# A change to a kernel

A Trainium2 kernel in raw Bass. Each change is traced through the code before it is run; then its result is given, and at the end why.

## The inputs

From the reference program:

~~~python
kernel_name = 'mk_seq_postln_d1_jaxref_r8_310f0e'
~~~

The reference program's inputs, by name, type and shape:

~~~text
L0_attn_x: float32 [16, 512, 128]
L0_attn_Wq: float32 [128, 128]
L0_attn_Wk: float32 [128, 128]
L0_attn_Wv: float32 [128, 128]
L0_attn_Wo: float32 [128, 128]
L0_attn_G1: float32 [128, 8]
L0_attn_G2: float32 [8, 128]
L0_attn_gamma: float32 [128]
L0_attn_beta: float32 [128]
L0_attn_theta: float32 [16, 1, 8]
L0_ffn_router_w: float32 [8, 128]
L0_ffn_rg: float32 [8, 128, 512]
L0_ffn_ru: float32 [8, 128, 512]
L0_ffn_rd: float32 [8, 512, 128]
L0_ffn_sg: float32 [128, 1024]
L0_ffn_su: float32 [128, 1024]
L0_ffn_sd: float32 [1024, 128]
~~~

## The kernel

This version passes the check below. Parts that the changes do not touch are left out, as marked.

~~~python
import concourse.bass as bass
from concourse import mybir
from contextlib import ExitStack
f32 = mybir.dt.float32
f32r = mybir.dt.float32r
bf16 = mybir.dt.bfloat16
i32 = mybir.dt.int32
u32 = mybir.dt.uint32
ALU = mybir.AluOpType
ACT = mybir.ActivationFunctionType
AX = mybir.AxisListType
P = 128
D = 128
B, S = 16, 512
NC = S // P
T = 64
# ... lines 17 to 29 left out
GROUPS = [(0, 4), (4, 4), (8, 2)]
# ... lines 31 to 36 left out
def build(nc, x, wqk, wvg, g1t, g2, wo, gamma, beta, theta, rwt, rg, ru, rd, sg, su, sd, out):
# ... lines 38 to 40 left out
    with ctx:
        def sb(name, shape, dt=f32):
            return ctx.enter_context(nc.sbuf_tensor(name, shape, dt))
        def sem(name):
            return ctx.enter_context(nc.semaphore(name))
# ... lines 46 to 50 left out
        causal = sb("causal", [P, T])
        before = sb("before", [P, P], bf16)
# ... lines 53 to 65 left out
        COARSE, FINE = S // 32, 32
        PARTS = 2 * (COARSE + FINE)
        table = sb("table", [P, 2, S])
# ... lines 69 to 75 left out
        wvg_hi, wvg_lo = we_hi[:, 1, 1, 0:2 * D], we_lo[:, 1, 1, 0:2 * D]
# ... lines 77 to 79 left out
        xhi = xgT_hi[:, 1, 0:2 * S].rearrange("p (i n) -> p i n", i=2)
        xlo = xgT_lo[:, 1, 0:2 * S].rearrange("p (i n) -> p i n", i=2)
        sq = sb("sq", [P, 2, S])
        QT = sb("QT", [P, 2, 2, 2, 2 * P])
        KT = sb("KT", [P, 2, 2, S])
# ... lines 85 to 91 stand in the diff
        shift_by, turns, sines = (steps[:, 2 * PARTS * i:2 * PARTS * (i + 1)].rearrange("p (i a) -> p i a", i=2) for i in range(3))
        angle = steps[:, 6 * PARTS:7 * PARTS]
        oT = sb("oT", [P, 2, S])
        th = sb("th", [P, 2, S])
        wvg_s = th[:, 1, 0:2 * D]
# ... lines 97 to 102 left out
        x1T = sb("x1T", [P, S])
# ... lines 104 to 118 left out
        seen = sb("seen", [P, 8], bf16)
# ... lines 120 to 139 left out
        xg = q_space[:, 0:2 * CT * RW].rearrange("p (e j d) -> p e j d", e=2, j=CT)
        ye = flat(VP)[:, 0:2 * CT * D].rearrange("p (e j d) -> p e j d", e=2, j=CT)
        wraw = flat(QT).rearrange("p (e g n) -> p e g n", e=2, g=2)
        wd = flat(KT)[:, 0:2 * FR].rearrange("p (e f d) -> p e f d", e=2, f=FR // P)
        with nc.sbuf_tensor("hidden_rounded", [P, FS // P, S], f32r) as place:
            hs_hi = place[:]
        he = sb("he", [P, 2, FR // P, S])
        sraw = [flat(he)[:, FS * i:FS * (i + 1)] for i in range(3)]
        hs = flat(he).rearrange("p (f n) -> p f n", n=S)
        hs_lo = [part[:, S * k:S * (k + 1)] for part in (flat(we_hi[:, 0]), flat(we_lo[:, 0]), xgT_hi[:, 0], xgT_lo[:, 0]) for k in (0, 1)]
        ac = q_space[:, 0:NB * NC * P].rearrange("p (i c d) -> p i c d", i=NB, c=NC)
# ... lines 151 to 159 left out
        EB2 = ctx.enter_context(nc.psum_tensor("energy_banks", [P, 2, 512], f32))
        EG2 = ctx.enter_context(nc.psum_tensor("energy_and_gate_banks", [P, 2, 512], f32))
        banks = [ctx.enter_context(nc.psum_tensor(f"bank{i}", [P, 512], f32)) for i in range(4)]
        PB, OB, SBK, GB, UB = banks[0:2], EG2[:, 0], banks[2], EG2[:, 1], banks[3]
        AV2 = EB2[:, :, 4 * T:8 * T]
        EB = [EB2[:, 0], EB2[:, 1], GB, UB]
        ld_w = sem("weights_loaded"); ld_q = sem("wqk_loaded"); ld_g = sem("wv_g1_g2_loaded"); ld_t = sem("theta_loaded"); z_vp = sem("values_cleared"); z_qm = sem("q_by_head_cleared"); ld_x = sem("x_loaded"); c_pool = sem("pool_constants"); c_id = sem("identity")
        c_dve = sem("dve_constants"); c_sin = sem("table_ready"); c_g = sem("g1g2_product"); a_wq = sem("wqk_hi_ready"); v_wq = sem("wqk_lo_ready"); v_ang = sem("angles_ready"); a_g = sem("g1g2_copied"); a_wvg = sem("wvg_hi_ready"); v_wvg = sem("wvg_lo_ready"); a_bf = sem("before_ready"); c_warm = sem("act_table_warm")
# ... lines 168 to 174 left out
        pe_av = sem("attention_out")
# ... lines 176 to 181 left out
        pe_dn = sem("shared_down")
        a_hh = sem("hidden_hi"); v_hl = sem("hidden_lo"); a_dT = sem("down_copied"); pe_dT = sem("down_turned_back")
# ... lines 184 to 189 stand in the diff
        v_x1 = sem("x1_ready"); v_lg = sem("logits_copied"); v_rt = sem("route_steps"); v_M = sem("choices_ready")
        v_gap = sem("gap_ready"); v_slot = sem("slots_ready"); v_pos = sem("positions_read")
# ... lines 192 to 207 left out
        def need(eng, s, value):
            if value > 0:
                eng.wait_ge(s, value)
# ... lines 211 to 227 left out
        def q_by_head(eng, par, g2, h, loaded):
            rows = slice(16 * h, 16 * h + 16)
            eng.dma_start(QM[rows, g2, h % 2].rearrange("p t c n -> p (t c n)"),
                          QT[rows, par, g2].rearrange("p t n -> p (t n)")).then_inc(loaded, 16)
# ... lines 232 to 248 left out
            return 8 * b + ((-1, 1) if b == B - 1 else (-1, 3))[k]
        def normed_by_act(b):
# ... lines 251 to 256 stand in the diff
            return within(f, 3, DIRECT + 2)
        def no_ffn(b):
            return DIRECT + 2 <= b < B
        def input_bank(n):
            return (UB if n == 1 else PB[0])[:]
        def position_bank(b):
            if no_ffn(b):
                return (UB[:] if b < B - 1 else PB[1])[:, 0:8 * NC]
# ... lines 265 to 285 left out
        def _(sp):
# ... lines 287 to 290 left out
            for dst, src in [(g1t_s, g1t), (g2_s, g2), (wvg_s[:, 0:D], wvg)]:
                sp.dma_start(dst, src).then_inc(ld_g, 16)
            for dst, src in [(bet[:], beta.rearrange("(o d) -> o d", o=1).broadcast_to([P, D])), (wo_s[:], wo), (rwt_s[:], rwt),
                             (gam[:], gamma.rearrange("(o d) -> o d", o=1).broadcast_to([P, D]))]:
                sp.dma_start(dst, src).then_inc(ld_w, 16)
# ... lines 296 to 304 left out
                sp.dma_start(wraw[:, par, 1], ru[e]).then_inc(e_ld, 16)
                sp.dma_start(wd[:, par], rd[e].rearrange("(f p) d -> p f d", p=P)).then_inc(e_ld, 16)
# ... lines 307 to 313 stand in the diff
                    need(sp, g_xb, b + 1)
                    sp.dma_start(xin[:, par], x_v[b + 2]).then_inc(ld_x, 16)
# ... lines 316 to 325 left out
                def double(f, fp, i):
                    need(sp, a_silu, 4 * f + 2 * i + 2)
                    need(sp, pe_av, 4 * (f - 1))
# ... lines 329 to 332 left out
                    for g2 in (0, 1):
                        rows = sq[P // 2 * g2:P // 2 * (g2 + 1), i]
                        for t2 in (0, 1):
                            if i == 0:
                                sp.dma_start(QT[t2::2, fp, :, g2], rows.rearrange("p (t n) -> p t n", t=2)).then_inc(once_ld[0], 16)
                            else:
                                sp.dma_start(KT[t2::2, fp, g2], rows).then_inc(once_ld[1], 16)
# ... lines 340 to 350 left out
                if within(b, -1, 14):
                    if b == -1:
                        sp.wait_ge(z_qm, 1)
                    need(sp, v_qk, 4 * b + 6)
                    for g2 in (0, 1):
# ... lines 356 to 361 stand in the diff
                    load_weights(0, 0)
                    keep_sum(SPARE, DIRECT)
# ... lines 364 to 413 left out
        def _(gp):
# ... lines 415 to 437 left out
            for n, rows in ((13, slice(0, T)), (14, slice(T, P))):
                gp.wait_ge(c_pool, n)
                g.affine_select(out=causal[rows], in_=causal[rows], compare_op=ALU.is_ge, fill=0.0, base=0,
                                pattern=[[1, T]], channel_multiplier=-1).then_inc(c_pool, 1)
# ... lines 442 to 444 left out
            for n, rows in ((16, slice(0, T)), (17, slice(T, P))):
                hm = headmask[rows].rearrange("p t (h j) -> p t h j", h=4)
# ... lines 447 to 449 left out
            for n, rows in ((18, slice(0, T)), (19, slice(T, P))):
                hm = headmask[rows].rearrange("p t (h j) -> p t h j", h=4)
# ... lines 452 to 455 left out
            g.iota(x1[:, 0, :, D], [[1, NC]], base=-2 * S, channel_multiplier=NC,
                   allow_small_or_imprecise_dtypes=True).then_inc(c_pool, 1)
            g.iota(x1[:, 1, :, D], [[1, NC]], base=-S, channel_multiplier=NC,
# ... lines 459 to 463 left out
            g.tensor_tensor(by_copy(wqk_lo), raw_by_copy, by_copy(wqk_hi.bitcast(f32)), ALU.subtract).then_inc(v_wq, 1)
# ... lines 465 to 472 stand in the diff
                for h in range(4, 8):
# ... lines 474 to 479 stand in the diff
                    need(gp, v_ve, 2 * n - 1)
# ... lines 481 to 484 left out
                def split_shared(i):
# ... lines 486 to 488 left out
                    g.tensor_tensor(lo, sraw[i], hi.bitcast(f32), ALU.subtract).then_inc(s_w, 1)
# ... lines 490 to 494 left out
                def dispatch(n, js):
# ... lines 496 to 500 left out
                    for j in js:
                        if n == B - 1 and j == 4:
                            first_rstd(B)
                        g.indirect_dma_start(out=xg_d, out_offset=bass.IndirectOffsetOnAxis(ap=slot[:, n % 2, j:j + 1], axis=0),
                                             in_=x1[:, n % 2, j % NC, :], in_offset=None, bounds_check=SLOTS - 1,
# ... lines 506 to 511 stand in the diff
                    need(gp, pe_E, 8 * b + 2)
# ... lines 513 to 515 left out
                    need(gp, pe_av, 4 * b + 1)
                    fill(4 * b - 3)
                    first_rstd(b)
                    need(gp, pe_av, 4 * b + 2)
                    fill(4 * b - 2)
                    need(gp, pe_av, 4 * b + 3)
                    fill(4 * b - 1)
                if 3 <= b < DIRECT + 2:
                    q = shared_turn(b)
                    need(gp, pe_av, 4 * b + 1)
# ... lines 526 to 528 left out
                    need(gp, pe_av, 4 * b + 2)
# ... lines 530 to 535 left out
                    need(gp, pe_av, 4 * b + 3)
# ... lines 537 to 541 left out
                elif b == DIRECT + 2:
                    need(gp, pe_av, 4 * b + 1)
# ... lines 544 to 547 left out
                    need(gp, pe_av, 4 * b + 2)
# ... lines 549 to 551 left out
                    need(gp, pe_av, 4 * b + 3)
# ... lines 553 to 608 left out
            def split(k, kp):
                for i in (0, 1):
# ... lines 611 to 613 left out
                    g.tensor_tensor(we_lo[:, kp, i], wraw[:, kp, i], we_hi[:, kp, i].bitcast(f32),
                                    ALU.subtract).then_inc(e_w, 1)
# ... lines 616 to 618 left out
            def step(e, par):
# ... lines 620 to 623 left out
                for n, (t0, cnt) in enumerate(GROUPS):
                    need(gp, e_y, 3 * e + n + 1)
                    for t in range(t0, t0 + cnt):
                        g.indirect_dma_start(out=sum_d, out_offset=bass.IndirectOffsetOnAxis(ap=goal_i[:, par, t:t + 1], axis=0),
# ... lines 628 to 640 left out
        def _(act):
            a = nc.scalar
            act.dma_start(theta_s[1::2], theta.rearrange("(h t d) i -> t h d i", t=2, d=HD)[1]).then_inc(ld_t, 16)
            act.wait_ge(c_pool, 1)
# ... lines 645 to 651 stand in the diff
            def silu(f, par, i):
                if projected_once(f):
# ... lines 654 to 656 left out
                    a.activation(sq[:, i], PB[i][:], ACT.Silu).then_inc(a_silu, 2)
# ... lines 658 to 664 left out
                a.activation(sq[:, i % 2], PB[i % 2][:], ACT.Silu).then_inc(a_silu, 1)
            def copy_out(b, c, par):
                need(act, pe_av, 4 * b + c + 1)
                need(act, pe_wo, b - 1)
                a.activation(oT[:, par, P * c:P * (c + 1)].rearrange("p (s n) -> p s n", s=2), AV2[:, :, T * c:T * (c + 1)],
                             ACT.Copy).then_inc(a_out, 1)
# ... lines 671 to 679 stand in the diff
                a.activation(dst, src, ACT.Tanh, scale=0.5).then_inc(a_th, 1)
            def shared_silu(b, f, q=None):
# ... lines 682 to 687 left out
            def hidden_hi(b, f, q=None):
                q = shared_turn(b) if q is None else q
                if q is not None:
# ... lines 691 to 694 left out
                    a.activation(hs_hi[:, f], sf[:, n % SF], ACT.Copy).then_inc(a_hh, 1)
            def copy_down(q):
                need(act, pe_dn, q + 1)
                need(act, pe_dT, q)
                a.activation(down_T(q), UB[:], ACT.Copy).then_inc(a_dT, 1)
# ... lines 700 to 711 left out
            def step(b, par):
                f, fp = b + 1, 1 - par
                front, core = within(b, -1, 14), within(b, 0, B - 1)
                def input_hi(n=f):
                    need(act, pe_xT, n + 1)
                    need(act, pe_vg, 2 * n)
                    a.activation(xhi[:, 0], input_bank(n), ACT.Copy).then_inc(a_xhi, 1)
                def rows_turned():
                    need(act, pe_x1T, b - 1)
                    a.activation(x1T[:], PB[1][:], ACT.Copy).then_inc(a_x1T, 1)
                def rows_hi():
                    need(act, a_x1T, b - 1)
                    a.activation(xhi[:, 1], x1T[:], ACT.Copy).then_inc(a_x1h, 1)
                def keys_by_token():
                    for i in (0, 1):
                        need(act, pe_kt, 2 * f + i + 1)
                        need(act, pe_S, NS * (f - 1))
                        a.activation(Kt[:, fp, 2 * i:2 * i + 2], PB[i][:].rearrange("p (c n) -> p c n", c=2),
                                     ACT.Copy).then_inc(a_kt, 1)
                def opening():
                    input_hi()
                    clear(q_space[:, 0:16 * P], 16 * P).then_inc(z_qm, 1)
                    act.wait_ge(v_ang, 1)
                    a.activation(sines[:], sines[:], ACT.Sin).then_inc(c_sin, 1)
                    act.wait_ge(ld_g, 3 * 16)
# ... lines 737 to 757 stand in the diff
                    copy_out(b, 0, par)
                    if b > 0:
                        silu(f, fp, 1)
                    silu(f, fp, 2)
                    copy_out(b, 1, par)
                    silu(f, fp, 3)
# ... lines 764 to 770 stand in the diff
                    keys_by_token()
                def with_feed_forward():
                    if b == 2:
                        input_hi()
# ... lines 775 to 780 stand in the diff
                        if shared_turn(b - 1) is not None:
# ... lines 782 to 787 stand in the diff
                    copy_out(b, 0, par)
                    shared_silu(b, 0)
# ... lines 790 to 812 left out
                def with_spare_pairs():
                    s0, s1 = spare_turn(b, 0), spare_turn(b, 1)
# ... lines 815 to 823 stand in the diff
                    silu(f, fp, 0)
                    if b == DIRECT + 2:
# ... lines 826 to 853 left out
                    second_choice(b, par)
                    if b == DIRECT + 2:
# ... lines 856 to 861 stand in the diff
                    copy_out(b, 0, par)
                    shared_silu(b, s1, SPARE)
# ... lines 864 to 870 left out
                elif b < 2:
                    first_blocks()
                elif b < DIRECT + 2:
                    with_feed_forward()
                elif b < B - 1:
                    with_spare_pairs()
                else:
                    last_block()
# ... lines 879 to 887 stand in the diff
                need(act, pe_gt, n + 1)
# ... lines 889 to 891 left out
                a.activation(sf[:, f % 2], (GB[:], EB2[:, 0])[f % 2], ACT.Silu).then_inc(a_sf, 1)
# ... lines 893 to 896 left out
            a.activation(xhi[:, 1], OB[:], ACT.Copy).then_inc(a_x1h, 1)
# ... lines 898 to 900 left out
            a.activation(x1T[:], PB[1][:], ACT.Copy).then_inc(a_x1T, 1)
# ... lines 902 to 907 left out
            a.activation(x1T[:], PB[1][:], ACT.Copy).then_inc(a_x1T, 1)
            act.wait_ge(pe_again, 2)
            act.wait_ge(pe_up, 8 * AGAIN)
            a.activation(xhi[:, 1], OB[:], ACT.Copy).then_inc(a_x1h, 1)
# ... lines 912 to 914 left out
            def split_late(r, n):
                need(act, m_x1T, n)
                a.activation(x1T[:], PB[1][:], ACT.Copy).then_inc(m_a, 1)
                need(act, m_a, n)
                need(act, pe_up, 8 * r)
                a.activation(xhi[:, 1], x1T[:], ACT.Copy).then_inc(a_x1h, 1)
            def step(e, par):
                def split(k, kp, groups):
                    for i in groups:
# ... lines 924 to 927 left out
                        a.activation(xgT_hi[:, kp, P * t0:P * (t0 + n)], PB[(3 * kp + i) % 2][:, 0:P * n],
                                     ACT.Copy).then_inc(e_hi, 1)
# ... lines 930 to 950 left out
            def group(g):
# ... lines 952 to 958 left out
                def shared_silu(f):
                    need(act, pe_gt, 8 * r + f + 1)
                    need(act, v_h, 8 * r + f - 1)
                    a.activation(sf[:, f % 2], (GB[:], EB2[:, 0])[f % 2], ACT.Silu).then_inc(a_sf, 1)
# ... lines 963 to 982 left out
        def _(dve):
# ... lines 984 to 986 left out
            def link(ins):
                n_c[0] += 1
                ins.then_inc(c_dve, 1)
# ... lines 990 to 1010 left out
            v.tensor_tensor(xlo[:, 0], PB[0][:], xhi[:, 0].bitcast(f32), ALU.subtract).then_inc(v_xlo, 1)
# ... lines 1012 to 1035 left out
            def mask(b, par, c):
                if within(b, 0, B - 1):
                    need(dve, pe_av, 4 * b + c - 1)
                    for i in (0, 1):
                        need(dve, pe_E, 8 * b + 2 * c + i + 1)
                        v.tensor_tensor(EM[:, c % 2, i].rearrange("p (r h) n -> p r h n", r=2),
                                        (EG2, EB2)[i][:, :, 0:4 * T].rearrange("p r (h n) -> p r h n", h=4),
                                        causal[:].unsqueeze(1).unsqueeze(1).broadcast_to([P, 2, 4, T]), ALU.mult).then_inc(v_mask, 1)
# ... lines 1044 to 1049 left out
            def shared_add(q, rows, bank=UB):
# ... lines 1051 to 1057 left out
                v.tensor_tensor(xs[:, q % 2], rows, bank[:].rearrange("p (c d) -> p c d", c=NC), ALU.add).then_inc(v_xs, 1)
# ... lines 1059 to 1065 left out
            def hidden_lo(b, f, q=None):
                q = shared_turn(b) if q is None else q
                if q is not None:
                    n = 8 * q + f
                    need(dve, a_hh, n + 1)
                    v.tensor_tensor(hs_lo[f], sf[:, n % SF], hs_hi[:, f].bitcast(f32), ALU.subtract).then_inc(v_hl, 1)
            def moments(src, dst, n, s_bn, s_ag):
                for c in range(NC):
                    v.bn_stats(st[:, c], src[:, c]).then_inc(s_bn, 1)
# ... lines 1075 to 1078 left out
            def scale_x1(b, buf):
# ... lines 1080 to 1082 left out
                for c in range(0 if normed_by_act(b) else NC):
                    v.tensor_scalar(x1[:, buf, c, 0:D], s1[:, c], mv2[:, c, 0:1], rr[:, buf, 0, c:c + 1],
                                    ALU.subtract, ALU.mult).then_inc(v_x1, 1)
                v.tensor_scalar(x1[:, buf, :, D], x1[:, buf, :, D], 2.0 * S, None, ALU.add).then_inc(v_tok, 1)
# ... lines 1087 to 1130 left out
            def copy_logits(b):
                need(dve, pe_lg, b - 1)
                v.tensor_copy(lg[:].rearrange("p c e -> p (c e)"), PB[1][:, 0:8 * NC]).then_inc(v_lg, 1)
# ... lines 1134 to 1141 left out
            def choices(b, par):
                R = 9 * (b - 2)
                v.tensor_tensor(gap[:], m8[:, :, 0], m8[:, :, 1], ALU.subtract).then_inc(v_rt, 1)
# ... lines 1145 to 1172 left out
            def step(b, par):
# ... lines 1174 to 1176 left out
                def input_lo(n=f):
                    need(dve, a_xhi, n + 1)
                    need(dve, pe_vg, 2 * n)
                    v.tensor_tensor(xlo[:, 0], input_bank(n), xhi[:, 0].bitcast(f32), ALU.subtract).then_inc(v_xlo, 1)
                def rows_of_block_lo():
                    need(dve, a_x1h, b - 1)
                    v.tensor_tensor(xlo[:, 1], x1T[:], xhi[:, 1].bitcast(f32), ALU.subtract).then_inc(v_x1l, 1)
# ... lines 1184 to 1385 left out
            def spread_hidden(r, f):
# ... lines 1387 to 1391 left out
                v.tensor_tensor(hs[:, f], sf[:, f % 2], (UB[:], EB2[:, 1])[f % 2], ALU.mult).then_inc(v_h, 1)
            def rows_lo(r):
                need(dve, a_x1h, r + 1)
                v.tensor_tensor(xlo[:, 1], OB[:], xhi[:, 1].bitcast(f32), ALU.subtract).then_inc(v_x1l, 1)
# ... lines 1396 to 1429 left out
            def split_late(n, r):
                need(dve, a_x1h, r + 1)
                v.tensor_tensor(xlo[:, 1], x1T[:], xhi[:, 1].bitcast(f32), ALU.subtract).then_inc(v_x1l, 1)
            def step(e, par):
# ... lines 1434 to 1446 left out
                def split(k, kp, groups):
                    for i in groups:
# ... lines 1449 to 1452 left out
                        cols = slice(P * t0, P * (t0 + n))
                        v.tensor_tensor(xgT_lo[:, kp, cols], PB[(3 * kp + i) % 2][:, 0:P * n],
                                        xgT_hi[:, kp, cols].bitcast(f32), ALU.subtract).then_inc(e_lo, 1)
# ... lines 1456 to 1466 left out
                def rows(n):
# ... lines 1468 to 1490 left out
            def group(g):
# ... lines 1492 to 1510 left out
                def hidden(f):
# ... lines 1512 to 1516 left out
                    v.tensor_tensor(hs[:, f], sf[:, f % 2], (UB[:], EB2[:, 1])[f % 2], ALU.mult).then_inc(v_h, 1)
# ... lines 1518 to 1574 left out
        def _(pe):
# ... lines 1576 to 1581 left out
            def project(f, i):
# ... lines 1583 to 1598 left out
                elif i == 2:
# ... lines 1600 to 1604 left out
                cols = slice(P * i, P * (i + 1))
                if once:
                    cols = slice(2 * P * i, 2 * P * (i + 1), 2)
                    three(PB[bank][:], wqk_hi[:, cols], wqk_lo[:, cols], xhi[:, 0], xlo[:, 0]).then_inc(pe_qk, 2)
                    return
                three(PB[bank][:], wqk_hi[:, cols], wqk_lo[:, cols], xhi[:, 0], xlo[:, 0]).then_inc(pe_qk, 1)
            def down_by_column(q, parts):
                for f in parts:
# ... lines 1613 to 1617 left out
                    ins = t.matmul(UB[:], sd_lo[:, f], hs_hi[:, f], start=False, stop=(f == 7))
                    if f == 7:
                        ins.then_inc(pe_dn, 1)
            def down_back(q, bank):
                need(pe, a_dT, q + 1)
                for c in range(NC):
                    ins = t.transpose(bank[:, P * c:P * (c + 1)], down_T(q)[:, P * c:P * (c + 1)], ident[:])
                ins.then_inc(pe_dT, 1)
            def from_states(b, par, c):
# ... lines 1627 to 1629 left out
                cols = slice(T * c, T * (c + 1))
                for crossed in (1, 0):
                    for s in (0, 1):
                        k, j = 2 * c + s, (s + crossed) % 2
                        rows = slice(T * j, T * j + T)
                        for half in (0, 1):
                            if k > 0:
                                o = T * half + 32 * j
                                ins = t.matmul(AV2[o:o + 32, s, cols], SM[rows, k - 1, 32 * half:32 * half + 32],
                                               QT[rows, par, c // 2, half, P * (c % 2) + T * s:P * (c % 2) + T * (s + 1)],
                                               start=True, stop=False)
                    if crossed:
# ... lines 1642 to 1656 stand in the diff
                front, core = within(b, -1, 14), within(b, 0, B - 1)
                back, route = within(b, 1, B), within(b, 2, B + 1)
                def energies(c):
# ... lines 1660 to 1663 left out
                        if b == 0:
                            need(pe, g_q0[c // 2], P // 2)
# ... lines 1666 to 1677 stand in the diff
                                    ins.then_inc(pe_E, 1)
                def state(c, i):
# ... lines 1680 to 1682 left out
                    if k == 0:
                        need(pe, a_kt, 2 * b + 2)
                        need(pe, a_v, 4 * b + 4)
# ... lines 1686 to 1688 left out
                    tok = slice(T * i, T * (i + 1))
                    for half in (0, 1):
                        for j in range(4):
                            ins = t.matmul(SBK[32 * j:32 * j + 32, 32 * half:32 * half + 32],
                                           Kt[tok, par, c, P * half + 32 * j:P * half + 32 * j + 32],
                                           v_rows(par, c, half, j // 2, tok), start=(k == 0 and half == 0), stop=True,
                                           skip_group_check=True)
                    ins.then_inc(pe_S, 1)
                def shared_gate(f, q=None):
                    q = shared_turn(b) if q is None else q
                    n = 8 * q + f
                    ff = slice(P * f, P * (f + 1))
# ... lines 1701 to 1706 left out
                    elif f in (0, 1, 3, 6):
# ... lines 1708 to 1710 left out
                def shared_up(f, q=None):
                    q = shared_turn(b) if q is None else q
                    n = 8 * q + f
                    ff = slice(P * f, P * (f + 1))
# ... lines 1715 to 1723 left out
                def states_and_out(c):
                    if c > 0 and core:
                        from_states(b, par, c - 1)
                    elif c == 0 and back:
# ... lines 1728 to 1734 left out
                    elif c == 0 and back:
# ... lines 1736 to 1740 left out
                def input_turned(n=f):
# ... lines 1742 to 1744 left out
                    for c in range(NC):
                        ins = t.transpose(input_bank(n)[:, P * c:P * (c + 1)], xin[:, n % 2, c], ident[:])
                    ins.then_inc(pe_xT, 1)
                def values_projected(i):
                    need(pe, a_silu, 4 * f + 4 if projected_once(f) else 4 * f + 3 + i)
# ... lines 1750 to 1756 stand in the diff
                    ins.then_inc(pe_vg, 1)
                def keys_turned():
                    need(pe, v_qk, 4 * f + 4)
                    for i in (0, 1):
                        need(pe, a_v, 4 * f + 2 * i + 2)
                        need(pe, a_th, 2 * f + i + 1)
                        for c in (0, 1):
                            for half in (0, 1):
                                ins = t.transpose(PB[i][:, 256 * c + P * half:256 * c + P * half + P],
                                                  KT[:, fp, half, P * (2 * i + c):P * (2 * i + c + 1)], ident[:])
                        ins.then_inc(pe_kt, 1)
                def opening():
                    input_turned()
                    pe.wait_ge(ld_g, 3 * 16)
                    t.matmul(PB[1][:, 0:D], g1t_s, g2_s, start=True, stop=True).then_inc(c_g, 1)
# ... lines 1772 to 1923 left out
            def turn_x1(b, par):
# ... lines 1925 to 1931 left out
                for c in range(NC):
                    ins = t.transpose(PB[1][:, P * c:P * (c + 1)], x1[:, par, c, 0:D], ident[:])
                ins.then_inc(pe_x1T, 1)
            def project_out(b):
# ... lines 1936 to 1940 left out
                for c in range(NC):
                    ins = t.matmul(PB[0][:, P * c:P * (c + 1)], oT[:, (b - 1) % 2, P * c:P * (c + 1)], wo_s[:],
                                   start=True, stop=True)
                ins.then_inc(pe_wo, 1)
            def logits(b):
                need(pe, a_x1T, b - 1)
                need(pe, a_silu, 4 * last(b + 1) + (0 if shared_turn(b) is not None else 2))
                for c in range(NC):
                    ins = t.matmul(PB[1][:, 8 * c:8 * c + 8], x1T[:, P * c:P * (c + 1)], rwt_s[:], start=True, stop=True)
                ins.then_inc(pe_lg, 1)
# ... lines 1951 to 1965 left out
            def three_r(dst, tok):
                t.matmul(dst, xhi[:, 0, tok], wvg_hi, start=True, stop=False)
# ... lines 1968 to 1975 stand in the diff
                ff = slice(P * f, P * (f + 1))
# ... lines 1977 to 1982 left out
                three((GB[:], EB2[:, 0])[f % 2], ws_hi[:, 0, ff], ws_lo[:, 0, ff], xhi[:, 1], xlo[:, 1]).then_inc(pe_gt, 1)
# ... lines 1984 to 1989 left out
                three((UB[:], EB2[:, 1])[f % 2], ws_hi[:, 1, ff], ws_lo[:, 1, ff], xhi[:, 1], xlo[:, 1]).then_inc(pe_up, 1)
            def spread_down(r, cs):
                need(pe, v_h, 8 * r + 7)
                need(pe, sd_ld, 16)
                for c in cs:
                    for f in range(8):
                        if c == 0 and f == 7:
                            need(pe, v_h, 8 * (r + 1))
                        ins = t.matmul(UB[:, P * c:P * (c + 1)], hs[:, f, P * c:P * (c + 1)], sd_s[:, f],
                                       start=(f == 0), stop=(f == 7))
                if NC - 1 in cs:
                    ins.then_inc(pe_dn, 1)
            def turn_again(k, rows):
                need(pe, a_x1h, RELOADED + k)
                need(pe, v_x1l, RELOADED + k)
                for c in range(NC):
                    ins = t.transpose(OB[:, P * c:P * (c + 1)], rows[:, c, 0:D], ident[:])
                ins.then_inc(pe_again, 1)
# ... lines 2008 to 2034 left out
            def turn_late(n):
                need(pe, m_x1[1 - n % 2], 16 * ((n + 1) // 2 + 1))
                for c in range(NC):
                    ins = t.transpose(PB[1][:, P * c:P * (c + 1)], x1t[:, 1 - n % 2, c], ident[:])
                ins.then_inc(m_x1T, 1)
            def step(e, par):
                def turn_rows(k, kp, groups):
                    need(pe, e_ldx, 16 * (k + 1))
                    for i in groups:
# ... lines 2044 to 2046 left out
                        for c in range(n):
                            ins = t.transpose(PB[bank][:, P * c:P * (c + 1)], xg[:, kp, t0 + c, 0:D], ident[:])
                        ins.then_inc(e_xT, 1)
                def gate_up(n):
                    cols = slice(P * GROUPS[n][0], P * (GROUPS[n][0] + GROUPS[n][1]))
# ... lines 2052 to 2055 left out
                    for f in range(4):
                        need(pe, e_h, 12 * e + 4 * n + f - 1)
                        ff = slice(P * f, P * (f + 1))
                        for gu in (0, 1):
                            if e == 0 and n == 0 and f == 1 and gu == 1:
                                pe.wait_ge(v_xs, EARLY)
                            three(EB[2 * gu + f % 2][:, 0:w], we_hi[:, par, gu, ff], we_lo[:, par, gu, ff],
                                  xgT_hi[:, par, cols], xgT_lo[:, par, cols]).then_inc((e_gt, e_gu)[gu], 1)
                def down(n):
# ... lines 2065 to 2067 left out
                    for c in range(GROUPS[n][1]):
                        for f in range(4):
                            ins = t.matmul((OB, SBK)[hp][:, P * c:P * (c + 1)], he[:, hp, f, P * c:P * (c + 1)],
                                           wd[:, par, f], start=(f == 0), stop=(f == 3))
                    ins.then_inc(e_dn, 1)
# ... lines 2073 to 2091 left out
            def group(g):
# ... lines 2093 to 2097 left out
                for f in range(8):
# ... lines 2099 to 2101 left out
                    three((GB[:], EB2[:, 0])[f % 2], ws_hi[:, 0, ff], ws_lo[:, 0, ff], xhi[:, 1], xlo[:, 1]).then_inc(pe_gt, 1)
# ... lines 2103 to 2105 left out
                    three((UB[:], EB2[:, 1])[f % 2], ws_hi[:, 1, ff], ws_lo[:, 1, ff], xhi[:, 1], xlo[:, 1]).then_inc(pe_up, 1)
# ... lines 2107 to 2109 left out
                for c in range(NC):
                    bank = GB if g == LATE - 1 and c > 1 else UB
                    for f in range(8):
                        if c == 0 and f == 7:
                            need(pe, v_h, 8 * (r + 1))
                        ins = t.matmul(bank[:, P * c:P * (c + 1)], hs[:, f, P * c:P * (c + 1)], sd_s[:, f],
                                       start=(f == 0), stop=(f == 7))
                    if g == LATE - 1 and c == 1:
                        ins.then_inc(m_half, 1)
                ins.then_inc(pe_dn, 1)
# ... lines 2120 to 2143 left out
~~~

## The check

Each version is built for the chip and then run in the instruction-level simulator with its race detector on. The run must end, and the outputs must be finite and agree with the reference within bounds. A version can fail by a data race, a semaphore race, a deadlock, NaN or inf, wrong values, a read of memory that it has not written, or a refusal by the build. The simulator fills memory that was never written with NaN and refuses most reads of bytes that still belong to an earlier tile. The race detector takes semaphore waits and drains, with what follows from them, as order. Queue order serves between TensorE's matmuls and transposes, except in the row-tile case below; on another engine it does not order a compute instruction's write after an earlier compute instruction's read, whatever the distance. It also counts as data races, when nothing orders them, two engines on one PSUM bank and 32-partition quadrant, reads included; two matmuls from different row tiles of one tiling mode into one bank and quadrant; and two Pool instructions in which different Q7 cores both read or both write the same 16 partitions, the cores being counted from each operand's start partition. A wait on an engine's compute instruction covers its earlier compute instructions. Most reads of SBUF or PSUM bytes last written under another tensor's name are refused, padding included.

## Change 1, to the kernel above

~~~diff
--- before.py
+++ after.py
@@ -85,7 +85,9 @@
         q_space = sb("QM", [P, 8 * S])
         QM = q_space[:, 0:4 * S].rearrange("p (g h t c n) -> p g h t c n", g=2, t=2, c=2, h=2)
         Kt = sb("Kt", [P, 2, NC, 256])
-        VP = sb("VP", [P, 2, NC, 512])
+        VP = sb("VP", [P, 2, 2, NC, 256])
+        VN = q_space[:, 4 * S:6 * S].rearrange("p (b c n) -> p b c n", b=2, c=NC)
+        VS = q_space[:, 6 * S:8 * S].rearrange("p (c n) -> p c n", c=NC)
         EM = sb("EM", [P, 2, 2, 8, T])
         SM = sb("SM", [P, NS, 128])
         steps = SM[:].rearrange("p k n -> p (k n)")
@@ -184,6 +186,7 @@
         a_x1h = sem("x1hi_ready"); v_x1l = sem("x1lo_ready"); a_sf = sem("shared_silu"); v_h = sem("shared_hidden"); v_xs = sem("shared_added")
         pe_pos = sem("positions")
         a_xhi = sem("xhi_ready"); a_silu = sem("silu_ready"); a_v = sem("v_ready"); a_th = sem("gate_ready")
+        a_vs = sem("values_staged"); g_vp = sem("values_by_pair"); vp_in = sem("values_moved"); z_vs = sem("staging_cleared")
         a_kt = sem("kt_ready"); a_out = sem("out_copied"); a_x1T = sem("x1T_ready"); a_tw = sem("route_tanh")
         v_xlo = sem("xlo_ready"); v_qk = sem("qk_turned"); v_mask = sem("energies_masked"); v_S = sem("state_masked")
         v_y = sem("gated"); v_bn = sem("stats"); v_ag = sem("moments"); v_lm = sem("means_negated"); v_ve = sem("variance_eps"); v_ln = sem("ln_steps")
@@ -251,6 +254,16 @@
             return shared_turn(b) is not None
         def normed_before(b):
             return min(max(b - 2, 0), DIRECT)
+        def by_pair(v, rows, upper, t2=None):
+            w = v[rows]
+            steps = [[40, 4]] if not upper else [[40, 2]]
+            return bass.AP(tensor=w.tensor, offset=w.offset + (16 + 48 * t2 if upper else 0), ap=[list(w.ap[0]), [128, 2 * NC], *steps, [1, 8]])
+        def heads(par, rows, upper, t2=None):
+            w = VN[rows, par]
+            steps = [[48, 2]] if not upper else []
+            return bass.AP(tensor=w.tensor, offset=w.offset + (16 + 16 * t2 if upper else 0), ap=[list(w.ap[0]), [64, 2 * NC], *steps, [1, 16]])
+        def groups_swapped(w):
+            return w[:, 0:D].rearrange("p (t j n) -> p j t n", t=2, j=2)
         def by_copy(w):
             return w.rearrange("p (h d t) -> p h t d", t=2, d=HD)
         def projected_once(f):
@@ -307,7 +320,15 @@
             def load_rows(e, par):
                 sp.dma_start(xg[:, par], xg_r[e]).then_inc(e_ldx, 16)
             xg_r = xg_d.rearrange("(e p j) d -> e p j d", e=E, p=P)
+            def move_values(b, par):
+                need(sp, a_vs, 3 * (b + 1))
+                need(sp, pe_av, 4 * (b - 1))
+                need(sp, z_vp, min(b, 1) + 1)
+                sp.dma_start(VP[T:P, par, 0], VS[0:T]).then_inc(vp_in, 16)
+                sp.dma_start(VP[0:T, par, 1], VS[T:P]).then_inc(vp_in, 16)
             def step(b, par):
+                if 0 < b < B:
+                    move_values(b, par)
                 if within(b, 0, 13):
                     need(sp, ld_x, 16 * (b + 2))
                     need(sp, pe_xT, b + 1)
@@ -356,6 +377,8 @@
                         need(sp, pe_E, 8 * b + 4 * g2 + 4)
                         for h in range(4 if b == -1 else 8):
                             q_by_head(sp, 1 - par, g2, h, g_qm[g2])
+                        if b == -1 and g2 == 0:
+                            move_values(0, 0)
                 if b == B:
                     sp.wait_ge(pe_av, 4 * B)
                     sp.dma_start(sd_s, sd.rearrange("(f p) d -> p f d", p=P)).then_inc(sd_ld, 16)
@@ -465,8 +488,10 @@
             g.memset(empty[:], 0.0).then_inc(c_pool, 1)
             gp.wait_ge(c_pool, 24)
             g.memset(empty[:].rearrange("p (j w) -> p j w", w=RW)[:, :, D:D + 1], NOWHERE).then_inc(c_pool, 1)
-            gp.wait_ge(a_wvg, 1)
-            g.tensor_tensor(wvg_lo, wvg_s, wvg_hi.bitcast(f32), ALU.subtract).then_inc(v_wvg, 1)
+            gp.wait_ge(a_wvg, 2)
+            g.tensor_tensor(wvg_lo[:, 0:D].rearrange("p (j t n) -> p j t n", j=2, t=2), groups_swapped(wvg_s),
+                            wvg_hi[:, 0:D].bitcast(f32).rearrange("p (j t n) -> p j t n", j=2, t=2), ALU.subtract).then_inc(v_wvg, 1)
+            g.tensor_tensor(wvg_lo[:, D:2 * D], wvg_s[:, D:2 * D], wvg_hi[:, D:2 * D].bitcast(f32), ALU.subtract).then_inc(v_wvg, 1)
             gp.wait_ge(z_qm, 1)
             gp.wait_ge(v_qk, 2)
             for g2 in (0, 1):
@@ -474,6 +499,13 @@
                     q_by_head(gp, 0, g2, h, g_q0[g2])
             xg_r = xg_d.rearrange("(e p j) d -> e p (j d)", e=E, p=P)
             gp.wait_ge(ld_w, 4 * 16)
+            def pair_values(b, par):
+                need(gp, a_v, 4 * b + 4)
+                need(gp, pe_av, 4 * (b - 1))
+                need(gp, z_vp, min(b, 1) + 1)
+                g.tensor_copy(by_pair(VP[:, par, 0], slice(0, T), 0), heads(par, slice(0, T), 0)).then_inc(g_vp, 1)
+                for t2 in (0, 1):
+                    g.tensor_copy(by_pair(VP[:, par, 1], slice(T, P), 1, t2), heads(par, slice(T, P), 1, t2)).then_inc(g_vp, 1)
             def step(b, par):
                 f = b + 1
                 def first_rstd(n):
@@ -506,6 +538,10 @@
                                              oob_is_err=False).then_inc(g_sc[n % 2], 16)
                 def fill(e):
                     gp.dma_start(xg_r[e], empty[:]).then_inc(g_fill, 16)
+                if b == -1:
+                    pair_values(0, 0)
+                elif 0 < b < B:
+                    pair_values(b, par)
                 if b in (1, 2):
                     gp.wait_ge(c_pool, 25)
                     gp.wait_ge(g_qm[1], loads_of_q(b))
@@ -645,7 +681,7 @@
             a.activation(warm[:], zeros[:, 0:1], ACT.Silu).then_inc(c_warm, 1)
             def clear(t, count):
                 return a.activation(t.rearrange("p (a n) -> p a n", n=P), zeros[:].unsqueeze(1).broadcast_to([P, count // P, P]), ACT.Copy)
-            clear(VP[:, 0].rearrange("p c n -> p (c n)"), 4 * 512).then_inc(z_vp, 1)
+            clear(VP[:, 0].rearrange("p s c n -> p (s c n)"), 4 * 512).then_inc(z_vp, 1)
             act.wait_ge(ld_q, 16)
             hi_by_copy, raw_by_copy = by_copy(wqk_hi), sq[:, 0].rearrange("p (h t d) -> p h t d", t=2, d=HD)
             a.activation(hi_by_copy, raw_by_copy, ACT.Copy).then_inc(a_wq, 1)
@@ -671,9 +707,7 @@
             def values(f, par, i):
                 need(act, pe_vg, 2 * f + i + 1)
                 need(act, pe_av, 4 * (f - 1))
-                for c in (0, 1):
-                    src = PB[i][:, 256 * c:256 * c + D].rearrange("p (j i d) -> p j i d", j=4, i=4)
-                    a.activation(vp_view(par, 2 * i + c), src, ACT.Copy).then_inc(a_v, 1)
+                a.activation(VN[:, par, 2 * i:2 * i + 2], PB[i][:].rearrange("p (c n) -> p c n", c=2)[:, :, 0:D], ACT.Copy).then_inc(a_v, 2)
                 need(act, v_y, f - 1)
                 src = PB[i][:].rearrange("p (c n) -> p c n", c=2)[:, :, D:2 * D]
                 dst = th[:, par].rearrange("p (c n) -> p c n", c=NC)[:, 2 * i:2 * i + 2]
@@ -737,21 +771,24 @@
                     act.wait_ge(c_g, 1)
                     a.activation(wvg_s[:, D:2 * D], PB[1][:, 0:D], ACT.Copy).then_inc(a_g, 1)
                     act.wait_ge(a_g, 1)
-                    a.activation(wvg_hi, wvg_s, ACT.Copy).then_inc(a_wvg, 1)
+                    a.activation(wvg_hi[:, 0:D].rearrange("p (j t n) -> p j t n", j=2, t=2), groups_swapped(wvg_s), ACT.Copy).then_inc(a_wvg, 1)
+                    a.activation(wvg_hi[:, D:2 * D], wvg_s[:, D:2 * D], ACT.Copy).then_inc(a_wvg, 1)
+                    clear(q_space[:, 6 * S:8 * S], 2 * S).then_inc(z_vs, 1)
                     for i in range(4):
                         silu(f, fp, i)
-                    act.wait_ge(z_vp, 1)
                     values(f, fp, 0)
                     values(f, fp, 1)
+                    stage_values(f, fp)
                     input_hi(1)
                     keys_by_token()
                 def first_blocks():
                     if b > 0:
                         input_hi()
                     else:
-                        clear(VP[:, 1].rearrange("p c n -> p (c n)"), 4 * 512).then_inc(z_vp, 1)
+                        clear(VP[:, 1].rearrange("p s c n -> p (s c n)"), 4 * 512).then_inc(z_vp, 1)
                     if b > 0:
                         copy_out(b - 1, 3, 1 - par)
+                        stage_values(b, par)
                     silu(f, fp, 0)
                     if b == 0:
                         silu(f, fp, 1)
@@ -764,7 +801,6 @@
                     if b == 0:
                         act.wait_ge(c_pool, 25)
                         a.activation(before[:], before_f, ACT.Copy).then_inc(a_bf, 1)
-                        act.wait_ge(z_vp, 2)
                     values(f, fp, 0)
                     values(f, fp, 1)
                     copy_out(b, 2, par)
@@ -775,6 +811,7 @@
                     copy_out(b - 1, 3, 1 - par)
                     if b > 2:
                         scaled(b - 1, par)
+                        stage_values(b, par)
                         input_hi()
                         rows_turned()
                         rows_hi()
@@ -782,6 +819,7 @@
                             copy_down(shared_turn(b - 1))
                         silu(f, fp, 0)
                     else:
+                        stage_values(b, par)
                         silu(f, fp, 0)
                         rows_turned()
                         rows_hi()
@@ -815,9 +853,11 @@
                     if b == DIRECT + 2:
                         copy_out(b - 1, 3, 1 - par)
                         scaled(b - 1, par)
+                        stage_values(b, par)
                         input_hi()
                         copy_down(shared_turn(b - 1))
                     else:
+                        stage_values(b, par)
                         input_hi()
                         copy_out(b - 1, 3, 1 - par)
                         shared_silu(b, s0, SPARE)
@@ -856,6 +896,7 @@
                         hidden_hi(b, s1, SPARE)
                 def last_block():
                     s0, s1 = spare_turn(b, 0), spare_turn(b, 1)
+                    stage_values(b, par)
                     shared_silu(b, s0, SPARE)
                     copy_out(b - 1, 3, 1 - par)
                     hidden_hi(b, s0, SPARE)
@@ -879,9 +920,14 @@
             def second_choice(b, par):
                 need(act, v_gap, b - 1)
                 a.activation(x1[:, par, :, D + 2], gapr[:], ACT.Tanh, scale=0.5).then_inc(a_tw, 1)
-            def vp_view(par, c):
-                v = VP[:, par, c]
-                return bass.AP(tensor=v.tensor, offset=v.offset, ap=[list(v.ap[0]), [128, 4], [40, 4], [1, 8]])
+            def stage_values(b, par):
+                need(act, a_v, 4 * b + 4)
+                need(act, vp_in, 32 * b)
+                if b == 0:
+                    act.wait_ge(z_vs, 1)
+                a.activation(by_pair(VS, slice(T, P), 0), heads(par, slice(T, P), 0), ACT.Copy).then_inc(a_vs, 1)
+                for t2 in (0, 1):
+                    a.activation(by_pair(VS, slice(0, T), 1, t2), heads(par, slice(0, T), 1, t2), ACT.Copy).then_inc(a_vs, 1)
             stage1(act, step)
             def spread_silu(r, f):
                 n = 8 * r + f
@@ -1642,15 +1688,16 @@
                         ins.then_inc(pe_sm, 1)
             def attend(b, par, c):
                 need(pe, pe_sm, 4 * b + c + 1)
+                need(pe, g_vp, 3 * (b + 1))
+                need(pe, vp_in, 32 * (b + 1))
                 cols = slice(T * c, T * (c + 1))
-                for i in range(4):
+                for g in (0, 1):
                     for s in (0, 1):
-                        keys = slice(T * s, T * (s + 1))
-                        for j in range(4):
-                            h = 4 * j + i
-                            ins = t.matmul(AV2[32 * j:32 * j + 32, s, cols], VP[keys, par, c, 32 * h:32 * h + 32],
-                                           EM[keys, c % 2, h % 8 // 4, h % 4 // 2 * 4 + h // 8 * 2 + h % 2],
-                                           start=(2 * c + s == 0 and i == 0), stop=(i == 3))
+                        for j in (0, 1):
+                            for t2 in (0, 1):
+                                o, pair = T * t2 + 32 * j, 32 * (4 * j + 2 * t2 + g)
+                                ins = t.matmul(AV2[o:o + 32, s, cols], VP[:, par, s, c, pair:pair + 32], EM[:, c % 2, j, 4 * t2 + 2 * s + g],
+                                               start=(2 * c + s == 0 and g == 0), stop=(g == 1))
                 ins.then_inc(pe_av, 1)
             def step(b, par):
                 f, fp = b + 1, 1 - par
@@ -1666,12 +1713,12 @@
                     need(pe, v_mask, 8 * b + 2 * c)
                     need(pe, a_out, 4 * b + c)
                     need(pe, a_sf, gates_before(b, c))
-                    for t2 in (0, 1):
-                        for s in (0, 1):
-                            tok = slice(T * s, T * (s + 1))
+                    for s in (0, 1):
+                        tok = slice(T * s, T * (s + 1))
+                        for t2 in (0, 1):
                             for r in range(4):
-                                rows = slice(32 * r, 32 * r + 32)
-                                ins = t.matmul((EG2, EB2)[r // 2][T * s:T * (s + 1), r % 2, 2 * T * t2:2 * T * (t2 + 1)],
+                                rows, o = slice(32 * r, 32 * r + 32), T * ((r + t2) % 2)
+                                ins = t.matmul((EG2, EB2)[r // 2][o:o + T, t2, 2 * T * s:2 * T * (s + 1)],
                                                KT[rows, par, t2, P * c + T * s:P * c + T * (s + 1)],
                                                QM[rows, c // 2, :, t2, c % 2, tok], start=True, stop=True)
                                 if t2 == 1 and s == 1 and r % 2 == 1:
@@ -1750,7 +1797,7 @@
                     if projected_once(f):
                         need(pe, v_y, f - 1)
                     if f == 0:
-                        pe.wait_ge(v_wvg, 1)
+                        pe.wait_ge(v_wvg, 2)
                     for c in (0, 1):
                         tok = slice(P * (2 * i + c), P * (2 * i + c + 1))
                         ins = three_r(PB[i][:, 256 * c:256 * c + 256], tok)
@@ -1968,8 +2015,7 @@
                 t.matmul(dst, xhi[:, 0, tok], wvg_lo, start=False, stop=False)
                 return t.matmul(dst, xlo[:, 0, tok], wvg_hi, start=False, stop=True)
             def v_rows(par, c, half, j, tok):
-                v = VP[tok, par, c]
-                return bass.AP(tensor=v.tensor, offset=v.offset + 256 * half + 128 * j, ap=[list(v.ap[0]), [40, 4], [1, 8]])
+                return VN[tok, par, c, T * j + 32 * half:T * j + 32 * half + 32]
             stage1(pe, step)
             def spread_pair(r, f):
                 n = 8 * r + f
~~~

### Trace

1. The hunks, in order.
- `VP` becomes `[P, 2, 2, NC, 256]`, the same bytes. `VN` is `q_space` columns 2048..3071, `VS` 3072..4095, both under the name "QM".
- New semaphores `a_vs`, `g_vp`, `vp_in`, `z_vs`.
- Pattern helpers `by_pair`, `heads`, `groups_swapped`.
- SP: `move_values`, two DMAs `VS` to `VP`.
- Pool: `wvg_lo` in two parts; `pair_values`, three copies `VN` to `VP`.
- ACT: `values` writes `VN` with `a_v` +2; `wvg_hi` in two parts; `VS` cleared; `stage_values`; two `z_vp` waits removed.
- PE: `attend` contracts 128 rows; energies change banks; `v_wvg` wait 2; `v_rows` reads `VN`.

2. Do the energy matmuls put two row tiles into one bank and quadrant? `rows = slice(32 * r, 32 * r + 32)` makes each r a 32-row tile. The old output `(EG2, EB2)[r // 2][T * s:T * (s + 1), r % 2, ...]` gave r = 0, 1, 2, 3 the banks EG2[0], EG2[1], EB2[0], EB2[1]: one bank per row tile. The new output is `[o:o + T, t2, 2 * T * s:...]` with `o = T * ((r + t2) % 2)`. For s = 0:
- t2=0: r=0 EG2[0] partitions 0-63; r=1 EG2[0] 64-127; r=2 EB2[0] 0-63; r=3 EB2[0] 64-127.
- t2=1: r=0 EG2[1] 64-127; r=1 EG2[1] 0-63; r=2 EB2[1] 64-127; r=3 EB2[1] 0-63.
s = 1 repeats this at columns 128..255. Each bank half keeps one row tile, so the energies do not collide among themselves.

3. Their neighbours on PE. `AV2 = EB2[:, :, 256:512]` shares both EB2 banks. The matmuls of `from_states` use `rows = slice(T * j, T * j + T)`, 64-row tiles, with output at `o = T * half + 32 * j`: quadrants 0 and 2 always take j = 0, quadrants 1 and 3 take j = 1. These lines are unchanged and of another tiling mode than the energies. The new `attend` matmuls use all 128 rows and follow `need(pe, pe_sm, 4 * b + c + 1)`. Their output `o = T * t2 + 32 * j` matches the quadrant map of `from_states`. Energies write columns 0..255 with `start=True` in the same banks as before and wait `a_out >= 4b + c`. No new row-tile conflict shows.

4. Accumulation in `attend`. For c = 0, s = 0, g = 0 four matmuls with `start=True` cover quadrants 0, 2, 1, 3 of bank 0, one each; g = 1 adds. For other chunks `from_states` opens each quadrant with `start=True`, and both g add. The Trainium skill, PSUM — Partial Sum Buffer, states that a first matmul clears only the quadrants it writes, so the four groups stay independent.

5. Bounds and counts of the patterns. `by_pair` lower: largest offset 128·7 + 40·3 + 7 = 1023, below 1024; 256 elements. `heads` lower: 64·7 + 48 + 15 = 511, below 512; 8·2·16 = 256 elements. Upper, t2 = 1: destination 64 + 896 + 40 + 7 = 1007, source 32 + 448 + 15 = 495; 128 elements each. Counts agree, but dimensions differ, (8,4,8) against (8,2,16) and (8,2,8) against (8,16). Whether the builder accepts that, the Trainium skill does not say.

6. Placement. Per 128-column group j the lower copy writes offsets 0, 40, 80, 120 from source 0, 8, 48, 56. The upper writes 16, 56 (source 16, 24) and 64, 104 (source 32, 40). Block index 2·t2 + g, width 32: block 0 gets lower slot 0 and upper slot 2; block 1 lower slot 1, upper slot 3; block 2 upper slot 0, lower slot 2; block 3 upper slot 1, lower slot 3. `groups_swapped` puts column groups in (j, t) order, so source 0..31 is t = 0 and 32..63 is t = 1. Block t2=0, g=0 holds heads 0 and 2 of the group in slots 0 and 2; block t2=1, g=0 holds head 0 in the upper form and head 2 in the lower. Energies for t2 = 0: even r at partitions 0-63, odd r above; for t2 = 1 reversed, agreeing with that crossing. `EM[..., j, 4*t2 + 2*s + g]` is bank t2, columns 128·s + 64·g, tile j = r // 2. `VP[0:T, par, 0]` and `VP[T:P, par, 0]` both hold tokens 0..63, and s = 1 holds tokens 64..127 in both halves. `v_rows` at `T*j + 32*half` picks group (j, t = half), the old heads 8·half + 4·j. `causal` was built for both halves. The fill of `QM` by head parity is unchanged.

7. First reads. `VN` is read only at columns `values` wrote: all 128 per chunk. The `VS` DMA reads all 1024 columns; `clear(q_space[:, 6 * S:8 * S], 2 * S)` writes them under "QM", and `stage_values(0)` waits `z_vs`; SP's `a_vs >= 3` covers it. `VP` gaps come from the clears; SP and Pool wait `z_vp` 1 at b = 0 and 2 afterwards, replacing the removed ACT waits.

8. Counts. `a_vs` = 3(b+1), `g_vp` = 3(b+1), `vp_in` = 32(b+1) after block b; each ACT branch calls `stage_values` once, block 0 in `opening`. `a_v` remains 4 per block. Can `vp_in >= 32(b+1)` be met by block b+1's DMAs? `move_values(b+1)` needs `a_vs >= 3(b+2)`, and `stage_values(b+1)` first waits `vp_in >= 32(b+1)`. That chain keeps one pair in flight and also orders the `VS` rewrite after its DMA read.

9. Rewrite of `VN[:, par]` by `values(f)`. Earlier readers belong to block f−2. It waits `pe_av >= 4(f−1)`, the last `attend` of f−2, which waited `g_vp` (Pool's reads) and `vp_in` (following `a_vs`, ACT's reads); PE's `state` reads were covered by that wait before. `VP[par]` rewrites wait `pe_av >= 4(b−1)` on both SP and Pool.

10. Pool cores. Copy one reads and writes from partition 0 over 0..63; the two upper copies start at 64 on both operands, so the same cores touch the same partitions. Against the first copy the partitions are disjoint. Both parities use identical starts.

11. Deadlock. At b = 1 `stage_values(1)` needs `a_v >= 8`, issued in step 0, and `vp_in >= 32` from `move_values(0, 0)`, which needs ACT's opening stage; that needs `values(0)`, hence `v_wvg` 2 from Pool, issued before Pool's `v_qk` wait. SP's move at step b precedes its Q loads for b+1; `stage_values(b)` sits behind `copy_out(b−1, 3)` and `scaled(b−1)`, which depend on block b−1. For b ≥ 1 Pool's `pair_values(b)` needs only earlier-step work. The waits in `scaled` are left out.

12. Later aliases. `xg` and `ac` overlay `VN` under the same name; `ye` overlays `VP`. `pe_av >= 4B` covers all block-15 staging through `g_vp` and `vp_in`. The first uses of `ac` are left out.

13. Weighing. No printed line shows a fault. The open points are the mismatched pattern dimensions and the unseen use of `ac`. The riskiest new access is the `VS` rewrite against its DMA, closed by `need(act, vp_in, 32 * b)`. The forecast is a pass.

Verdict before the run: it passes the check (chance of passing: 62 in 100).

### Result

The version failed with a data race.

~~~text
RaceCondition: Serialization hazard (Pool instruction with Q7 core 0 reading SBUF partitions 64-79 then Pool instruction with Q7 core 4 reading SBUF partitions 64-79): the earlier instruction is Pool instruction #46 and engine Pool is only synchronized with Pool instructions through #35 when the current instruction issues; two Q7 cores both reading, or both writing, the same 16 SBUF partitions at the same time can corrupt data and hang the Pool engine (seen on trn2 hardware). Make the Pool engine wait for the earlier instruction's completion before it issues the current one.
Earlier instruction:
I-985 :  PL TensorCopy out=[dt.float32@VP_set+263232:[[4096, 64], [128, 8], [40, 2], [1, 8]]] in=[dt.float32@QM_set+264224:[[4096, 64], [64, 8], [1, 16]]]  update:S[values_by_pair]++1
Current instruction:
I-987 :  PL TensorTensor wait:S[x_loaded]>=16 out=[dt.float32@xb_set:[[1024, 128], [1, 512]]] in=[dt.float32@xin_set:[[1024, 128], [1, 512]], dt.float32@bet_set:[[128, 128], [0, 4], [1, 128]]] op=AluOpType.add  update:S[x_beta]++1
~~~

## Trying a fix

The earlier instruction, #46, is the last copy of `pair_values(0, 0)`: 64 partitions from partition 64, so Q7 core 0 takes 64-79. The current one is a `TensorTensor` on 128 partitions into `xb`, in which core 4 takes 64-79. Its only wait is `x_loaded`, and Pool is synchronized only through #35. Step 10 compared the three copies with one another, not with their full-width Pool neighbours. The change's upper copies set this off. The slip exists on both sides: full-width work of the preceding step likely comes before the upper copies without a covering wait. A repair can order Pool around both copies. `g_vp` serves: its count is 3b + 1 after the lower copy, whose cores match full-width work, and 3(b + 1) after the last. A wait on each covers all earlier Pool instructions.

~~~diff
--- before.py
+++ after.py
@@ -505,6 +505,8 @@
                 need(gp, z_vp, min(b, 1) + 1)
                 g.tensor_copy(by_pair(VP[:, par, 0], slice(0, T), 0), heads(par, slice(0, T), 0)).then_inc(g_vp, 1)
+                need(gp, g_vp, 3 * b + 1)
                 for t2 in (0, 1):
                     g.tensor_copy(by_pair(VP[:, par, 1], slice(T, P), 1, t2), heads(par, slice(T, P), 1, t2)).then_inc(g_vp, 1)
+                need(gp, g_vp, 3 * (b + 1))
             def step(b, par):
                 f = b + 1
~~~

The first wait puts the upper copies after all earlier Pool work, and the second puts later Pool work after them. The two upper copies use the same cores on the same partitions. Pool waits only for copies it has already issued, so no cycle or uncounted increment arises, and the counts for PE stay 3(b + 1). The remaining risk is a second fault that the first one hid, in left-out waits or in left-out uses of the upper half of `q_space`. Chance of passing: 71 in 100.

The patched version failed with a data race.

~~~text
RaceCondition: Serialization hazard (Pool instruction with Q7 core 4 reading SBUF partitions 64-79 then Pool instruction with Q7 core 0 reading SBUF partitions 64-79): the earlier instruction completes at semaphore $186 >= 128 and engine Pool has only waited for $186 >= 0 when the current instruction issues; two Q7 cores both reading, or both writing, the same 16 SBUF partitions at the same time can corrupt data and hang the Pool engine (seen on trn2 hardware). Make the Pool engine wait for the earlier instruction's completion before it issues the current one.
Earlier instruction:
[cut]
~~~

### A second try, on top of the first

The first fault is gone, but the patch fell short: a `g_vp` wait covers earlier compute, not the completion of a DMA that Pool issued. The earlier instruction, cut from the message, completes at $186 >= 128, and core 4 reads 64-79. That is likely the eighth `indirect_dma_start` of a `dispatch`: `j % NC` and `j == 4` suggest eight calls, each adding 16 to `g_sc`, so 128. The instruction in which core 0 reads 64-79 is likely an upper copy, as those start at partition 64. A wait for each scatter would need counts from left-out lines. ACT has no Q7 cores and already reads `VN` in `stage_values`, so it can take both upper copies. `a_vs` then counts 5 a block, `g_vp` counts 1, and ACT waits for `z_vp` itself.

~~~diff
--- before.py
+++ after.py
@@ -322,5 +322,5 @@
             xg_r = xg_d.rearrange("(e p j) d -> e p j d", e=E, p=P)
             def move_values(b, par):
-                need(sp, a_vs, 3 * (b + 1))
+                need(sp, a_vs, 5 * (b + 1))
                 need(sp, pe_av, 4 * (b - 1))
                 need(sp, z_vp, min(b, 1) + 1)
@@ -505,8 +505,5 @@
                 need(gp, z_vp, min(b, 1) + 1)
                 g.tensor_copy(by_pair(VP[:, par, 0], slice(0, T), 0), heads(par, slice(0, T), 0)).then_inc(g_vp, 1)
-                need(gp, g_vp, 3 * b + 1)
-                for t2 in (0, 1):
-                    g.tensor_copy(by_pair(VP[:, par, 1], slice(T, P), 1, t2), heads(par, slice(T, P), 1, t2)).then_inc(g_vp, 1)
-                need(gp, g_vp, 3 * (b + 1))
+                need(gp, g_vp, b + 1)
             def step(b, par):
                 f = b + 1
@@ -926,4 +923,5 @@
                 need(act, a_v, 4 * b + 4)
                 need(act, vp_in, 32 * b)
+                need(act, z_vp, min(b, 1) + 1)
                 if b == 0:
                     act.wait_ge(z_vs, 1)
@@ -931,4 +929,5 @@
                 for t2 in (0, 1):
                     a.activation(by_pair(VS, slice(0, T), 1, t2), heads(par, slice(0, T), 1, t2), ACT.Copy).then_inc(a_vs, 1)
+                    a.activation(by_pair(VP[:, par, 1], slice(T, P), 1, t2), heads(par, slice(T, P), 1, t2), ACT.Copy).then_inc(a_vs, 1)
             stage1(act, step)
             def spread_silu(r, f):
@@ -1691,5 +1690,5 @@
             def attend(b, par, c):
                 need(pe, pe_sm, 4 * b + c + 1)
-                need(pe, g_vp, 3 * (b + 1))
+                need(pe, g_vp, b + 1)
                 need(pe, vp_in, 32 * (b + 1))
                 cols = slice(T * c, T * (c + 1))
~~~

Pool keeps only the copy from partition 0, whose cores match full-width work. PE sees ACT's copies through `vp_in`, since SP issues its DMAs after `a_vs` reaches 5(b + 1). The rewrite of `VP[par]` follows the `pe_av` wait that `values` made a step earlier. No wait closes a cycle. What remains is a hidden fault in left-out lines, such as another user of `q_space` or of `VP`, and the new arithmetic. Chance of passing: 73 in 100.

The patched version passed the check.

The pass confirms that both upper copies on ACT, with `a_vs` at 5 a block and `g_vp` at 1, satisfy the check; it was not run on a chip. It cures the fault, since no new Pool compute copy starts at partition 64. The scatter reading guessed at left-out lines and stays unproven. Given up: Pool's part in the upper copies. SP's two DMAs now also wait for ACT's copies into `VP`, which they do not read. No run tested `need(gp, g_vp, b + 1)` alone.

## Why change 1 failed

The deciding rule is the check's: Q7 cores are counted from each operand's start partition, and two Pool instructions with no order between them conflict when different cores both read or both write the same 16 partitions, whatever tensors they touch. Each older `affine_select` on `causal` stands behind a `gp.wait_ge(c_pool, n)`, and later Pool waits such as `gp.wait_ge(c_pool, 24)` follow it.

The second message names an earlier Pool instruction that completes at a semaphore count and that no wait on Pool covered. A wait on a Pool compute instruction covers the earlier compute, so this was likely a DMA that Pool issued, whose completion such a wait does not cover. The instruction itself is cut from the message.

The message reports corruption and hangs on trn2. This kernel was not run on a chip.

The trace in hindsight. Step 10 stopped too early. What it says of the three new copies among themselves holds, but it compared them only with each other and said nothing of the other Pool instructions around them.

The add into `xb` is left out, but the printed code was enough to raise the question. In the failing version `g_vp` is waited on only by PE, in `attend`. Pool's `step` holds instructions that start at partition 0, such as `g.tensor_tensor(lo, sraw[i], hi.bitcast(f32), ALU.subtract)`, and it issues `indirect_dma_start` calls. Each neighbour that gives the upper partitions to other cores needed a wait or a proven chain, and for a DMA that chain has to start from its completion.

Step 13's list of open points leaves out the order of the upper copies against the rest of Pool's work, and its choice of the `VS` rewrite as the riskiest new access was wrong. Step 11 is also wrong where it puts `stage_values(b)` behind `copy_out(b−1, 3)` and `scaled(b−1)`: in the `else` branch of `with_spare_pairs` and in `last_block` it comes before that `copy_out`, and neither `first_blocks` nor the `else` branch of `with_feed_forward` shows a `scaled` before it. The failure did not come from that.

To carry over. When a change adds or moves a Pool instruction, or removes a wait between two, compare its core-to-partition map, operand by operand, with every unsynchronized Pool instruction before and after it, whatever tensors they touch. Where different cores both read or both write the same 16 partitions, look for a wait on Pool that covers the earlier one's completion, directly or through a chain. Include the DMAs that Pool issues: a wait on a later Pool compute instruction does not show that they have completed.
